# A change to a kernel

A Trainium2 kernel in raw Bass. Each change is traced through the code before it is run; then its result is given, and at the end why.

## The inputs

From the reference program:

~~~python
kernel_name = 'mk_dlrm_tower_d1_rec_r8_3e640b'
~~~

The reference program's inputs, by name, type and shape:

~~~text
dense_ctx: float32 [2048, 16]
ids: int32 [2048, 32]
tbl_0: float32 [1250, 64]
tbl_1: float32 [1250, 64]
tbl_2: float32 [1000, 64]
tbl_3: float32 [12500, 64]
tbl_4: float32 [125000, 64]
tbl_5: float32 [1250, 64]
tbl_6: float32 [1000, 64]
tbl_7: float32 [1250, 64]
tbl_8: float32 [1250, 64]
tbl_9: float32 [125000, 64]
tbl_10: float32 [1000, 64]
tbl_11: float32 [12500, 64]
tbl_12: float32 [1000, 64]
tbl_13: float32 [1000, 64]
tbl_14: float32 [125000, 64]
tbl_15: float32 [1000, 64]
tbl_16: float32 [1000, 64]
tbl_17: float32 [12500, 64]
tbl_18: float32 [1250, 64]
tbl_19: float32 [1000, 64]
tbl_20: float32 [12500, 64]
tbl_21: float32 [1000, 64]
tbl_22: float32 [1250, 64]
tbl_23: float32 [1000, 64]
tbl_24: float32 [1000, 64]
tbl_25: float32 [1000, 64]
tbl_26: float32 [1250, 64]
tbl_27: float32 [1250, 64]
tbl_28: float32 [12500, 64]
tbl_29: float32 [12500, 64]
tbl_30: float32 [1000, 64]
tbl_31: float32 [1000, 64]
W_top1: float32 [512, 512]
b_top1: float32 [512]
W_top2: float32 [512, 256]
b_top2: float32 [256]
W_top3: float32 [256, 1]
L0_rec_kernel: float32 [64, 496, 64]
~~~

## The kernel

This version passes the check below.

~~~python
from contextlib import ExitStack
import numpy as np
import concourse.bass as bass
from concourse import mybir
F32 = mybir.dt.float32
F32R = mybir.dt.float32r
I32 = mybir.dt.int32
U32 = mybir.dt.uint32
ALU = mybir.AluOpType
ACT = mybir.ActivationFunctionType
BATCH, FIELDS, DIM, DENSE = 2048, 32, 64, 16
H1, H2 = 512, 256
PAIRS = FIELDS * (FIELDS - 1) // 2
PHASES = FIELDS // 2
N = 256
SUBS = N // 128
TILES = BATCH // N
K_COLS = PAIRS * DIM
PIECE = 1024
PIECES = K_COLS // PIECE
K_LOADS = (PIECES + 1) // 2
Z_BLOCKS = (PAIRS + DENSE) // 128
H1_BLOCKS, H2_BLOCKS = H1 // 128, H2 // 128
MLP_STEPS = H1_BLOCKS + H2_BLOCKS + 1
MLP_AT = {n + 1: n for n in range(MLP_STEPS)}
STAGE_SLOTS = 8
MOVING_SLOTS = 4
T_SLOTS = 2
PROD_SLOTS = 4
SUM_LAG = 3
K_SLOTS = 5
def plan():
    k_order, at = [], {}
    for m in range(PHASES):
        at[(2 * m, 2 * m + 1)] = len(k_order) * DIM
        k_order.append((2 * m, 2 * m + 1))
        for k in ([m - 1] if m % 2 else []) + list(range(m - m % 2)):
            for c in (2 * m, 2 * m + 1):
                for r in (2 * k, 2 * k + 1):
                    at[(r, c)] = len(k_order) * DIM
                    k_order.append((r, c))
    items = []
    for m in range(PHASES):
        if m % 2:
            chunks = [(at[(2 * m - 2, c)], 2 * DIM, c) for c in (2 * m, 2 * m + 1)]
            chunks += [(at[(2 * n, 2 * n + 1)], DIM, 2 * n + 1) for n in (m - 1, m)]
            items.append({"m": m, "k": m - 1, "tail": m // 2, "chunks": chunks})
        for k in range(0, m - 1, 2):
            chunks = [(at[(2 * kk, c)], 2 * DIM, c) for kk in (k, k + 1) for c in (2 * m, 2 * m + 1)]
            items.append({"m": m, "k": k, "tail": None, "chunks": chunks})
    def pair_row(r, c):
        return r * (FIELDS - 1) - r * (r - 1) // 2 + c - r - 1
    z_rows = [None] * (PAIRS + DENSE)
    per_bank = 2 * len(items) // Z_BLOCKS
    for i, item in enumerate(items):
        bank, s = divmod(i, per_bank)
        for q, (_, columns, c) in enumerate(item["chunks"]):
            row = 128 * (2 * bank + s % 2) + 32 * q + 2 * (s // 2)
            if columns == DIM:
                z_rows[row] = pair_row(c - 1, c)
                z_rows[row + 1] = PAIRS + 2 * item["tail"] + q - 2
            else:
                k = item["k"] + (q // 2 if item["tail"] is None else 0)
                z_rows[row] = pair_row(2 * k, c)
                z_rows[row + 1] = pair_row(2 * k + 1, c)
    assert sorted(z_rows) == list(range(PAIRS + DENSE))
    return [pair_row(r, c) for r, c in k_order], items, z_rows
HALVES = (slice(0, 64), slice(64, 128))
K_ORDER, ITEM_LIST, Z_ROWS = plan()
ITEMS = len(ITEM_LIST)
Z_BANKS = Z_BLOCKS // 2
ITEMS_PER_BANK = ITEMS // Z_BANKS
FIRST_ITEM = [next(i for i, x in enumerate(ITEM_LIST) if x["m"] >= m) for m in range(PHASES)]
LAST_ITEM = [max(i for i, x in enumerate(ITEM_LIST) if m in {c // 2 for _, _, c in x["chunks"]})
             for m in range(PHASES)]
LAST_USE = [max(i for i, x in enumerate(ITEM_LIST) if k in (x["k"], x["k"] + 1))
            for k in range(PHASES)]
TAIL_ITEM = [i for i, x in enumerate(ITEM_LIST) if x["tail"] is not None]
EARLY = 4
PREPARE = {i: [] for i in range(ITEMS + 1)}
for _p in range(EARLY, PHASES):
    PREPARE[max(LAST_ITEM[_p - MOVING_SLOTS] + 1, FIRST_ITEM[_p] - 6, 2 * _p - 7)].append((0, _p))
for _p in range(EARLY - 1):
    PREPARE[FIRST_ITEM[PHASES - 1] + 2 + 2 * _p].append((1, _p))
PREPARE[ITEMS].append((1, EARLY - 1))
FIRST_EARLY = 2
PREPARE_FIRST = {i: [] for i in range(ITEMS + 1)}
for _p in range(FIRST_EARLY, PHASES):
    PREPARE_FIRST[max(LAST_ITEM[_p - MOVING_SLOTS] + 1 if _p >= MOVING_SLOTS else 0,
                      FIRST_ITEM[_p] - min(6, _p // 2))].append((0, _p))
for _i in PREPARE:
    PREPARE_FIRST[_i] += [x for x in PREPARE[_i] if x[0]]
def last_piece(i):
    return max(col + width - 1 for col, width, _ in ITEM_LIST[i]["chunks"]) // PIECE
K_LEAD = 14
K_AHEAD = 3
K_EARLY = {-2: 5, -1: 3, 0: 1, FIRST_ITEM[2]: 2, FIRST_ITEM[3]: 2, FIRST_ITEM[4]: 1,
           FIRST_ITEM[5]: 1, FIRST_ITEM[6]: 1, FIRST_ITEM[7]: 1}
K_LOWER_AT = {i: [] for i in range(-2, ITEMS)}
_place = [i for i, n in K_EARLY.items() for _ in range(n)]
for _piece in range(len(_place), PIECES):
    _first = next(i for i in range(ITEMS) if last_piece(i) >= _piece)
    _place.append(max(_place[-1], _first - K_LEAD))
K_UPPER_AT = {i: [] for i in range(-2, ITEMS)}
for _piece in range(PIECES):
    K_LOWER_AT[_place[_piece]].append(_piece)
    K_UPPER_AT[_place[max(0, _piece - K_AHEAD)]].append(_piece)
K_POOL_AT = {7 + n: [piece] for n, piece in enumerate(range(12, PIECES - 3, 2))}
K_POOL_AT[PHASES - 1] = [PIECES - 3, PIECES - 1]
POOL_PIECES = [piece for pieces in K_POOL_AT.values() for piece in pieces]
assert not any(piece % 2 for piece in POOL_PIECES)
def pool_prepares(last):
    return sum(piece <= last for piece in POOL_PIECES)
def wait_count(engine, semaphore, count):
    if isinstance(count, int) and count <= 0:
        return
    engine.wait_ge(semaphore, count)
def dlrm_tower(nc, ids, tables, kernel, w1, b1, w2, b2, w3, dense, sel_in, ident_in, y_out):
    ctx = ExitStack()
    with ctx:
        def sb(name, shape, dt=F32):
            return ctx.enter_context(nc.sbuf_tensor(name, shape, dt))
        def sem(name):
            return ctx.enter_context(nc.semaphore(name))
        def prod_slot(i):
            return prod[:, i // 2 % (PROD_SLOTS // 2), :, i % 2, :]
        k_halves = sb("k_halves", [128, K_COLS], F32R)
        stage = sb("stage", [128, STAGE_SLOTS, SUBS, 2 * DIM])
        e_t = sb("e_t", [128, PHASES, N])
        moving = sb("moving", [128, MOVING_SLOTS, 2, 2, N], F32R)
        prod = sb("prod", [128, PROD_SLOTS // 2, 4, 2, N])
        k_raw = sb("k_raw", [128, K_SLOTS - 1, PIECE])
        w1_sb = k_raw[:, 0:2, :].rearrange("p a (b n) -> p (a b) n", n=H1)
        w2_sb = k_raw[:, 2].rearrange("p (b n) -> p b n", n=H2)
        z_sb = sb("z_sb", [128, Z_BLOCKS, N])
        h1_sb = sb("h1_sb", [128, H1_BLOCKS, N])
        k_slot = [k_raw[:, s, :] for s in range(K_SLOTS - 1)] + [h1_sb[:].rearrange("p b n -> p (b n)")]
        y_sb = h1_sb[0:1, 0, :]
        h2_sb = sb("h2_sb", [128, H2_BLOCKS, N])
        w3_sb = sb("w3_sb", [128, H2_BLOCKS])
        b1_sb = sb("b1_sb", [128, H1_BLOCKS])
        b2_sb = sb("b2_sb", [128, H2_BLOCKS])
        sel = sb("sel", [128, 94])
        ident = sb("ident", [128, 128])
        idx = sb("idx", [128, 2, 32], I32)
        t_ps = ctx.enter_context(nc.psum_tensor("t_ps", [128, T_SLOTS, 4, N], F32))
        z_ps = ctx.enter_context(nc.psum_tensor("z_ps", [128, Z_BANKS, 2, N], F32))
        e_ps = ctx.enter_context(nc.psum_tensor("e_ps", [128, 512], F32))
        mlp_ps = ctx.enter_context(nc.psum_tensor("mlp_ps", [128, 512], F32))
        ident_loaded = sem("ident_loaded")
        sel_loaded = sem("sel_loaded")
        mlp_weights_loaded = sem("mlp_weights_loaded")
        k_loaded = [sem(f"k_loaded{s}") for s in range(K_SLOTS)]
        k_rounded = sem("k_rounded")
        k_prepared = sem("k_prepared")
        k_prepared_pool = sem("k_prepared_pool")
        idx_loaded = [sem(f"idx_loaded{h}") for h in range(2)]
        first_idx_loaded = sem("first_idx_loaded")
        gathered = [sem(f"gathered{s}") for s in range(STAGE_SLOTS)]
        transposed = sem("transposed")
        upper_ready = sem("upper_ready")
        lower_ready = sem("lower_ready")
        moving_ready = sem("moving_ready")
        dense_loaded = [sem(f"dense_loaded{s}") for s in range(2)]
        half_formed = sem("half_formed")
        half_multiplied = sem("half_multiplied")
        items_summed = sem("items_summed")
        z_stored = sem("z_stored")
        mlp_formed = sem("mlp_formed")
        mlp_stored = sem("mlp_stored")
        y_written = sem("y_written")
        slots_granted = sem("slots_granted")
        def all_tiles(engine, tile):
            tile(0, True, False)
            with engine.Fori(1, TILES - 1) as t:
                tile(t, False, False)
            tile(TILES - 1, False, True)
        def wait_for_k(engine, piece):
            engine.wait_ge(k_prepared, piece + 1 - pool_prepares(piece))
            wait_count(engine, k_prepared_pool, pool_prepares(piece))
        def k_lower(tensor_tensor, prepared, piece):
            here, there = HALVES[piece % 2], HALVES[1 - piece % 2]
            cols = slice(piece * PIECE, (piece + 1) * PIECE)
            tensor_tensor(k_halves[there, cols], k_slot[piece // 2 % K_SLOTS][here],
                          k_halves[here, cols], ALU.subtract).then_inc(prepared, 1)
        block = ctx.enter_context(nc.Block())
        @block.gpsimd
        def _(pool):
            half_pairs = PHASES // 2
            def load_idx(t, half):
                for s in range(STAGE_SLOTS):
                    wait_count(pool, gathered[s], (t * 2 + half - 1) * 64)
                pool.dma_start(idx[:, half, :], ids[t, half]).then_inc(idx_loaded[half], 16)
            def tile(t, first, last):
                for p in range(PHASES):
                    half = p // half_pairs
                    if p % half_pairs == 0:
                        if first and half == 0:
                            pool.wait_ge(first_idx_loaded, 16)
                        else:
                            pool.wait_ge(idx_loaded[half], (t + half) * 16)
                    wait_count(pool, transposed, t * PHASES + p - STAGE_SLOTS + 1)
                    pool.sem_inc(slots_granted, 1)
                    for field in range(2):
                        for sub in range(SUBS):
                            column = (p % half_pairs) * 4 + 2 * field + sub
                            pool.indirect_dma_start(
                                stage[:, p % STAGE_SLOTS, sub, field * DIM:(field + 1) * DIM], None,
                                tables[2 * p + field],
                                bass.IndirectOffsetOnAxis(
                                    ap=idx[:, half, column:column + 1].bitcast(U32), axis=0),
                            ).then_inc(gathered[p % STAGE_SLOTS], 16)
                    if p == half_pairs - 1:
                        load_idx(t, 1)
                    if first:
                        for piece in K_POOL_AT.get(p, []):
                            pool.wait_ge(k_rounded, piece + 1)
                            k_lower(nc.gpsimd.tensor_tensor, k_prepared_pool, piece)
                    if p == PHASES - 1 and not last:
                        load_idx(t + 1, 0)
            all_tiles(pool, tile)
        @block.sync
        def _(sp):
            def load_k(load):
                if load >= K_SLOTS:
                    wait_for_k(sp, 2 * (load - K_SLOTS) + 1)
                partitions = 128 if 2 * load + 1 < PIECES else 64
                sp.dma_start(k_slot[load % K_SLOTS][0:partitions], kernel[load, 0:partitions]
                             ).then_inc(k_loaded[load % K_SLOTS], 16)
            def after_piece(piece):
                if piece % 2 and piece // 2 + K_SLOTS < K_LOADS:
                    load_k(piece // 2 + K_SLOTS)
                if piece == PIECES - 1:
                    wait_for_k(sp, piece)
                    for to, source in ((w1_sb, w1), (w2_sb, w2), (w3_sb[:], w3), (b1_sb[:], b1),
                                       (b2_sb[:], b2)):
                        sp.dma_start(to, source).then_inc(mlp_weights_loaded, 16)
            def load_dense(t, tail):
                i = TAIL_ITEM[tail]
                wait_count(sp, items_summed, t * ITEMS + i - PROD_SLOTS + 1)
                sp.dma_start(prod_slot(i)[DIM:DIM + 1, 2:4, :], dense[t, tail]
                             ).then_inc(dense_loaded[tail % 2], 16)
            def tile(t, first, last):
                for i in range(ITEMS):
                    if first:
                        for piece in K_LOWER_AT[i]:
                            after_piece(piece)
                    if i + 1 in TAIL_ITEM:
                        load_dense(t, TAIL_ITEM.index(i + 1))
                if not last:
                    load_dense(t + 1, 0)
            sp.dma_start(ident[:], ident_in).then_inc(ident_loaded, 16)
            load_k(0)
            load_k(1)
            sp.dma_start(sel[:], sel_in).then_inc(sel_loaded, 16)
            for load in range(2, K_SLOTS):
                load_k(load)
            load_dense(0, 0)
            for piece in K_LOWER_AT[-2] + K_LOWER_AT[-1]:
                after_piece(piece)
            all_tiles(sp, tile)
        @block.tensor
        def _(pe):
            def transpose_pair(t, p):
                g = t * PHASES + p
                uses = 2 * t + p // STAGE_SLOTS + 1
                pe.wait_ge(gathered[p % STAGE_SLOTS], uses * 64)
                wait_count(pe, upper_ready, g)
                for sub in range(SUBS):
                    last = nc.tensor.transpose(e_ps[:, sub * 128:(sub + 1) * 128],
                                               stage[:, p % STAGE_SLOTS, sub, :], ident[:])
                last.then_inc(transposed, 1)
            def form(t, i, first):
                item = ITEM_LIST[i]
                if first:
                    wait_for_k(pe, last_piece(i))
                pe.wait_ge(moving_ready, t * PHASES + item["m"] + 1)
                for q, (col, width, c) in enumerate(item["chunks"]):
                    if q % 2 == 0:
                        wait_count(pe, half_multiplied, 2 * (t * ITEMS + i - T_SLOTS) + q // 2 + 1)
                    for half in range(2):
                        last = nc.tensor.matmul(
                            t_ps[0:width, i % T_SLOTS, q, :], k_halves[:, col:col + width],
                            moving[:, (c // 2) % MOVING_SLOTS, c % 2, half, :],
                            start=(half == 0), stop=(half == 1))
                    if q % 2:
                        last.then_inc(half_formed, 1)
            def sum_two(t, i):
                bank, s = divmod(i, ITEMS_PER_BANK)
                selector = slice(30 - s, 62 - s)
                start, stop = s == 0, s == ITEMS_PER_BANK - 2
                two = prod[:, i // 2 % (PROD_SLOTS // 2)]
                pe.wait_ge(half_multiplied, 2 * (t * ITEMS + i + 2))
                tails = [ITEM_LIST[i + j]["tail"] for j in range(2)]
                for tail in tails:
                    if tail is not None:
                        pe.wait_ge(dense_loaded[tail % 2],
                                   (t * (len(TAIL_ITEM) // 2) + tail // 2 + 1) * 16)
                if start:
                    wait_count(pe, z_stored, (t - 1) * Z_BANKS + bank + 1)
                for q in range(4):
                    if q < 2 or tails == [None, None]:
                        last = nc.tensor.matmul(z_ps[32 * q:32 * q + 32, bank], sel[:, selector],
                                                two[:, q], start=start, stop=stop)
                        continue
                    out = z_ps[32 * q:32 * q + 32, bank]
                    if start:
                        nc.tensor.matmul(out.rearrange("p j (a n) -> p (j a) n", n=128), sel[:, 62:94],
                                         ident[:].unsqueeze(1).to_broadcast([128, 2 * SUBS, 128]),
                                         start=True, stop=False)
                    for j, tail in enumerate(tails):
                        rows = 128 if tail is None else DIM + 1
                        last = nc.tensor.matmul(out[:, j, :], sel[0:rows, selector],
                                                two[0:rows, q, j, :], start=False,
                                                stop=stop and j == 1)
                last.then_inc(items_summed, 2)
            def mlp_step(t, n, final=False):
                if n == 0:
                    pe.wait_ge(mlp_weights_loaded, 5 * 16)
                    pe.wait_ge(z_stored, (t + 1) * Z_BANKS)
                elif final:
                    stored = n if n in (H1_BLOCKS, MLP_STEPS - 1) else n - 1
                    wait_count(pe, mlp_stored, t * MLP_STEPS + stored)
                else:
                    pe.wait_ge(mlp_stored, t * MLP_STEPS + n)
                ps = e_ps if final and n % 2 else mlp_ps
                if n < H1_BLOCKS:
                    out, source, blocks = ps[:, 0:N], z_sb, Z_BLOCKS
                    weights = w1_sb[:, :, n * 128:(n + 1) * 128]
                elif n < MLP_STEPS - 1:
                    j = n - H1_BLOCKS
                    out, source, blocks = ps[:, 0:N], h1_sb, H1_BLOCKS
                    weights = w2_sb[:, :, j * 128:(j + 1) * 128]
                else:
                    out, source, blocks = ps[0:1, 0:N], h2_sb, H2_BLOCKS
                    weights = w3_sb[:].unsqueeze(2)
                for b in range(blocks):
                    last = nc.tensor.matmul(out, weights[:, b, :], source[:, b, :], start=(b == 0),
                                            stop=(b == blocks - 1))
                last.then_inc(mlp_formed, 1)
            def tile(t, first, last):
                for i in range(ITEMS + 1):
                    for ahead, p in (PREPARE_FIRST if first else PREPARE)[i]:
                        if not (last and ahead):
                            transpose_pair(t + ahead, p)
                    if i < ITEMS:
                        form(t, i, first)
                        if i == 0 and not first:
                            sum_two(t - 1, ITEMS - 2)
                        elif i % 2 and i > 1:
                            sum_two(t, i - SUM_LAG)
                        if i in MLP_AT and not first:
                            mlp_step(t - 1, MLP_AT[i])
            pe.wait_ge(ident_loaded, 16)
            for p in range(FIRST_EARLY):
                transpose_pair(0, p)
            pe.wait_ge(sel_loaded, 16)
            all_tiles(pe, tile)
            sum_two(TILES - 1, ITEMS - 2)
            pe.wait_ge(upper_ready, TILES * PHASES)
            for n in range(MLP_STEPS):
                mlp_step(TILES - 1, n, final=True)
        @block.vector
        def _(dve):
            def prepare_k(i):
                for piece in K_LOWER_AT[i]:
                    if piece not in POOL_PIECES:
                        dve.wait_ge(k_rounded, piece + 1)
                        k_lower(nc.vector.tensor_tensor, k_prepared, piece)
            def e_lower(t, p):
                dve.wait_ge(upper_ready, t * PHASES + p + 1)
                for field, here in enumerate(HALVES):
                    done = nc.vector.tensor_tensor(
                        moving[here, p % MOVING_SLOTS, field, 1, :], e_t[here, p, :],
                        moving[here, p % MOVING_SLOTS, field, 0, :], ALU.subtract)
                done.then_inc(lower_ready, 1)
            def multiply(t, i):
                item = ITEM_LIST[i]
                k, slot, target = item["k"], i % T_SLOTS, prod_slot(i)
                wait_count(dve, items_summed, t * ITEMS + i - PROD_SLOTS + 1)
                for h in range(2):
                    dve.wait_ge(half_formed, 2 * (t * ITEMS + i) + h + 1)
                    if h == 0 or item["tail"] is None:
                        nc.vector.tensor_tensor(
                            target[:, 2 * h:2 * h + 2, :], t_ps[:, slot, 2 * h:2 * h + 2, :],
                            e_t[:, k + h:k + h + 1, :].to_broadcast([128, 2, N]), ALU.mult
                        ).then_inc(half_multiplied, 1)
                    else:
                        nc.vector.tensor_tensor(
                            target[0:DIM, 2:4, :], t_ps[0:DIM, slot, 2:4, :], e_t[0:DIM, k:k + 2, :],
                            ALU.mult).then_inc(half_multiplied, 1)
            def prepare(t, i, first, last):
                for ahead, p in (PREPARE_FIRST if first else PREPARE)[i]:
                    if not (last and ahead):
                        e_lower(t + ahead, p)
            def tile(t, first, last):
                for i in range(ITEMS):
                    if first:
                        prepare(t, i, first, last)
                        prepare_k(i)
                    multiply(t, i)
                    if not first:
                        prepare(t, i, first, last)
                prepare(t, ITEMS, first, last)
            for p in range(FIRST_EARLY):
                prepare_k(p - FIRST_EARLY)
                e_lower(0, p)
            all_tiles(dve, tile)
        @block.scalar
        def _(act):
            def k_upper(piece):
                load = piece // 2
                act.wait_ge(k_loaded[load % K_SLOTS], (load // K_SLOTS + 1) * 16)
                here = HALVES[piece % 2]
                nc.scalar.copy(k_halves[here, piece * PIECE:(piece + 1) * PIECE],
                               k_slot[load % K_SLOTS][here]).then_inc(k_rounded, 1)
            def e_upper(t, p):
                act.wait_ge(transposed, t * PHASES + p + 1)
                if not isinstance(t, int) or t > 0:
                    act.wait_ge(half_multiplied, 2 * ((t - 1) * ITEMS + LAST_USE[p] + 1))
                nc.scalar.copy(e_t[:, p, :], e_ps[:, 0:N])
                before = t if p >= MOVING_SLOTS else t - 1
                wait_count(act, half_formed, 2 * (before * ITEMS + LAST_ITEM[p - MOVING_SLOTS] + 1))
                for field, here in enumerate(HALVES):
                    done = nc.scalar.copy(moving[here, p % MOVING_SLOTS, field, 0, :],
                                          e_ps[here, 0:N])
                done.then_inc(upper_ready, 1)
            def e_across(t, p):
                act.wait_ge(lower_ready, t * PHASES + p + 1)
                for field, here in enumerate(HALVES):
                    done = nc.scalar.copy(moving[HALVES[1 - field], p % MOVING_SLOTS, field],
                                          moving[here, p % MOVING_SLOTS, field])
                done.then_inc(moving_ready, 1)
            def store_z(t, bank):
                act.wait_ge(items_summed, t * ITEMS + (bank + 1) * ITEMS_PER_BANK)
                nc.scalar.copy(z_sb[:, 2 * bank:2 * bank + 2, :], z_ps[:, bank]).then_inc(z_stored, 1)
            def mlp_step(t, n, final=False):
                act.wait_ge(mlp_formed, t * MLP_STEPS + n + 1)
                ps = e_ps if final and n % 2 else mlp_ps
                if n < H1_BLOCKS:
                    nc.scalar.activation(h1_sb[:, n, :], ps[:, 0:N], ACT.Relu,
                                         bias=b1_sb[:, n:n + 1]).then_inc(mlp_stored, 1)
                elif n < MLP_STEPS - 1:
                    j = n - H1_BLOCKS
                    nc.scalar.activation(h2_sb[:, j, :], ps[:, 0:N], ACT.Relu,
                                         bias=b2_sb[:, j:j + 1]).then_inc(mlp_stored, 1)
                else:
                    nc.scalar.copy(y_sb, ps[0:1, 0:N]).then_inc(mlp_stored, 1)
                    act.wait_ge(mlp_stored, (t + 1) * MLP_STEPS)
                    act.dma_start(y_out[t], y_sb).then_inc(y_written, 16)
            def tile(t, first, last):
                waiting = []
                for i in range(ITEMS + 1):
                    now = [(t + ahead, p) for ahead, p in (PREPARE_FIRST if first else PREPARE)[i]
                           if not (last and ahead)]
                    for which in now:
                        e_upper(*which)
                        if first and i < ITEMS:
                            e_across(*which)
                    bank, s = divmod(i - SUM_LAG + 1, ITEMS_PER_BANK)
                    if s == 0 and bank > 0:
                        store_z(t, bank - 1)
                    if i == ITEMS and not last:
                        store_z(t, Z_BANKS - 1)
                    for which in waiting:
                        e_across(*which)
                    waiting = [] if first and i < ITEMS else now
                    if first and i < ITEMS:
                        for piece in K_UPPER_AT[i]:
                            k_upper(piece)
                    if i in MLP_AT and not first:
                        mlp_step(t - 1, MLP_AT[i])
                for which in waiting:
                    e_across(*which)
                if not first:
                    act.wait_ge(y_written, t * 16)
            act.dma_start(idx[:, 0, :], ids[0, 0]).then_inc(first_idx_loaded, 16)
            for p in range(FIRST_EARLY):
                for piece in K_UPPER_AT[p - FIRST_EARLY]:
                    k_upper(piece)
                e_upper(0, p)
                e_across(0, p)
            all_tiles(act, tile)
            store_z(TILES - 1, Z_BANKS - 1)
            for n in range(MLP_STEPS):
                mlp_step(TILES - 1, n, final=True)
            act.wait_ge(y_written, TILES * 16)
def kernel(**inputs):
    import concourse.bacc as bacc
    from concourse.bass_utils import run_bass_kernel_spmd
    nc = bacc.Bacc("TRN2", target_bir_lowering=False, num_devices=1)
    arrays = {}
    def give(name, array):
        array = np.ascontiguousarray(array)
        arrays[name] = array
        return nc.dram_tensor(name, array.shape, mybir.dt.from_np(array.dtype),
                              kind="ExternalInput").ap()
    ids = np.asarray(inputs["ids"]).reshape(TILES, SUBS, 128, 2, PHASES // 2, 2)
    ids = give("ids_in", ids.transpose(0, 3, 2, 4, 5, 1).reshape(TILES, 2, 128, 32))
    tables = [give(f"table_{f}", inputs[f"tbl_{f}"]) for f in range(FIELDS)]
    k = np.asarray(inputs["L0_rec_kernel"])[:, K_ORDER, :].reshape(DIM, PIECES, PIECE)
    k = np.concatenate([k, k[:, :2 * K_LOADS - PIECES]], axis=1).transpose(1, 0, 2)
    k = give("kernel_in", k.reshape(K_LOADS, 2 * DIM, PIECE))
    w1 = give("w1_in", np.asarray(inputs["W_top1"])[Z_ROWS].reshape(Z_BLOCKS, 128, H1).transpose(1, 0, 2))
    b1 = give("b1_in", np.asarray(inputs["b_top1"]).reshape(H1_BLOCKS, 128).T)
    w2 = give("w2_in", np.asarray(inputs["W_top2"]).reshape(H1_BLOCKS, 128, H2).transpose(1, 0, 2))
    b2 = give("b2_in", np.asarray(inputs["b_top2"]).reshape(H2_BLOCKS, 128).T)
    w3 = give("w3_in", np.asarray(inputs["W_top3"]).reshape(H2_BLOCKS, 128).T)
    dense = np.asarray(inputs["dense_ctx"]).reshape(TILES, N, DENSE // 2, 2)
    dense = give("dense_in", dense.transpose(0, 2, 3, 1).reshape(TILES, DENSE // 2, 1, 2, N))
    sel = np.zeros((128, 94), np.float32)
    sel[0:64, 30] = 1.0
    sel[64:128, 31] = 1.0
    sel = give("sel_in", sel)
    ident = give("ident_in", np.eye(128, dtype=np.float32))
    y = nc.dram_tensor("y_out", (TILES, 1, N), F32, kind="ExternalOutput").ap()
    dlrm_tower(nc, ids, tables, k, w1, b1, w2, b2, w3, dense, sel, ident, y)
    result = run_bass_kernel_spmd(nc, [arrays], core_ids=[0])
    return result.results[0]["y_out"].reshape(BATCH, 1)
~~~

## The check

Each version is built for the chip and then run in the instruction-level simulator with its race detector on. The run must end, and the outputs must be finite and agree with the reference within bounds. A version can fail by a data race, a semaphore race, a deadlock, NaN or inf, wrong values, a read of memory that it has not written, or a refusal by the build. The simulator fills memory that was never written with NaN and refuses most reads of bytes that still belong to an earlier tile.

## Change 1, to the kernel above

~~~diff
--- before.py
+++ after.py
@@ -23,12 +23,12 @@
 H1_BLOCKS, H2_BLOCKS = H1 // 128, H2 // 128
 MLP_STEPS = H1_BLOCKS + H2_BLOCKS + 1
 MLP_AT = {n + 1: n for n in range(MLP_STEPS)}
-STAGE_SLOTS = 8
+STAGE_SLOTS = 4
 MOVING_SLOTS = 4
 T_SLOTS = 2
-PROD_SLOTS = 4
-SUM_LAG = 3
-K_SLOTS = 5
+PROD_SLOTS = 6
+SUM_LAG = 5
+K_SLOTS = 4
 def plan():
     k_order, at = [], {}
     for m in range(PHASES):
@@ -183,13 +183,19 @@
             cols = slice(piece * PIECE, (piece + 1) * PIECE)
             tensor_tensor(k_halves[there, cols], k_slot[piece // 2 % K_SLOTS][here],
                           k_halves[here, cols], ALU.subtract).then_inc(prepared, 1)
+        def summed_before(t, i):
+            slots, pair = PROD_SLOTS // 2, i // 2
+            if pair >= slots:
+                return t * ITEMS + 2 * (pair - slots + 1)
+            before = max(k for k in range(ITEMS // 2) if k % slots == pair)
+            return (t - 1) * ITEMS + 2 * (before + 1)
         block = ctx.enter_context(nc.Block())
         @block.gpsimd
         def _(pool):
             half_pairs = PHASES // 2
             def load_idx(t, half):
                 for s in range(STAGE_SLOTS):
-                    wait_count(pool, gathered[s], (t * 2 + half - 1) * 64)
+                    wait_count(pool, gathered[s], (t * 2 + half - 1) * (half_pairs // STAGE_SLOTS) * 64)
                 pool.dma_start(idx[:, half, :], ids[t, half]).then_inc(idx_loaded[half], 16)
             def tile(t, first, last):
                 for p in range(PHASES):
@@ -237,7 +243,7 @@
                         sp.dma_start(to, source).then_inc(mlp_weights_loaded, 16)
             def load_dense(t, tail):
                 i = TAIL_ITEM[tail]
-                wait_count(sp, items_summed, t * ITEMS + i - PROD_SLOTS + 1)
+                wait_count(sp, items_summed, summed_before(t, i))
                 sp.dma_start(prod_slot(i)[DIM:DIM + 1, 2:4, :], dense[t, tail]
                              ).then_inc(dense_loaded[tail % 2], 16)
             def tile(t, first, last):
@@ -263,7 +269,7 @@
         def _(pe):
             def transpose_pair(t, p):
                 g = t * PHASES + p
-                uses = 2 * t + p // STAGE_SLOTS + 1
+                uses = t * (PHASES // STAGE_SLOTS) + p // STAGE_SLOTS + 1
                 pe.wait_ge(gathered[p % STAGE_SLOTS], uses * 64)
                 wait_count(pe, upper_ready, g)
                 for sub in range(SUBS):
@@ -347,8 +353,11 @@
                         form(t, i, first)
                         if i == 0 and not first:
                             sum_two(t - 1, ITEMS - 2)
-                        elif i % 2 and i > 1:
+                        elif i % 4 == 1 and i > 1:
                             sum_two(t, i - SUM_LAG)
+                            sum_two(t, i - SUM_LAG + 2)
+                        elif i == ITEMS - 1:
+                            sum_two(t, ITEMS - 4)
                         if i in MLP_AT and not first:
                             mlp_step(t - 1, MLP_AT[i])
             pe.wait_ge(ident_loaded, 16)
@@ -377,7 +386,7 @@
             def multiply(t, i):
                 item = ITEM_LIST[i]
                 k, slot, target = item["k"], i % T_SLOTS, prod_slot(i)
-                wait_count(dve, items_summed, t * ITEMS + i - PROD_SLOTS + 1)
+                wait_count(dve, items_summed, summed_before(t, i))
                 for h in range(2):
                     dve.wait_ge(half_formed, 2 * (t * ITEMS + i) + h + 1)
                     if h == 0 or item["tail"] is None:
@@ -457,7 +466,7 @@
                         e_upper(*which)
                         if first and i < ITEMS:
                             e_across(*which)
-                    bank, s = divmod(i - SUM_LAG + 1, ITEMS_PER_BANK)
+                    bank, s = divmod(i - 2, ITEMS_PER_BANK)
                     if s == 0 and bank > 0:
                         store_z(t, bank - 1)
                     if i == ITEMS and not last:
~~~

### Trace

1. The hunks in order.
 - Constants: `STAGE_SLOTS` 8→4, `PROD_SLOTS` 4→6, `SUM_LAG` 3→5, `K_SLOTS` 5→4. These resize `stage`, `prod`, `k_raw`, `k_slot` and the lists `gathered`, `k_loaded`.
 - `summed_before(t, i)` is new and gives an `items_summed` target.
 - `load_idx`: the factor `half_pairs // STAGE_SLOTS` enters the `gathered` wait.
 - `load_dense`: waits `summed_before`.
 - `transpose_pair`: `uses` counts `PHASES // STAGE_SLOTS` per tile.
 - PE tile: sums are issued two at a time at `i % 4 == 1`, plus one at `ITEMS - 1`.
 - `multiply`: waits `summed_before`.
 - ACT tile: `i - SUM_LAG + 1` becomes `i - 2`.

2. Space. Per partition `stage` goes from 8192 to 4096 bytes, `prod` from 16384 to 24576 and `k_raw` from 16384 to 12288. The net is 0 bytes. `w1_sb` uses `k_raw[:, 0:2]` and `w2_sb` uses `k_raw[:, 2]`; with three slots, index 2 is the last one, so every view exists. `k_slot` becomes three of these plus `h1_sb`.

3. Counts from `plan()`. Odd m gives 1+(m-1)/2 items and even m gives m/2, so `ITEMS` is 64, two banks of 32. `PIECES` is 31 and `K_LOADS` is 16. `TAIL_ITEM` is 0, 2, 6, 12, 20, 30, 42, 56.

4. Are gathers still counted correctly? Each slot serves 4 pairs per tile. PE waits `uses = 4t + p//4 + 1`: t=0, p=0 gives 64; p=4 gives 128; t=1, p=0 gives 320, the fifth use. Pool waits `transposed >= 16t + p - 3` before refilling, and pair p-4 is the previous occupant. Use u+1 of a slot is therefore issued only after the transpose that waited for all of use u, so no later increment can complete an earlier count.

5. Is `idx` overwritten while gathers read it? For half 1 of tile t, the wait is 2t·2·64, all four uses of every earlier tile. For half 0 of tile t+1 it is (2t+1)·2·64, which includes both uses made by half 0 of tile t. Both reach the last gather that reads that half, and step 4 makes the counts unambiguous.

6. Does the K ring still turn with four slots? `load_k(load)` waits for pieces through 2(load-4)+1, exactly the previous occupant. `K_UPPER_AT[-2]` holds pieces 0 to 7, which are loads 0 to 3, all issued up front. Pieces 8 to 10 at -1 need loads 4 and 5, hence pieces through 3; DVE lowers 0 to 4 in its first `prepare_k(-2)`, before anything there waits on ACT's later work. Pieces 12, 13 at i=1 need load 6 and pieces through 5, lowered at -1. Pieces 14, 15 at i=2 need load 7 and pieces through 7, also lowered at -1. Piece 16 at i=4 needs load 8 and pieces through 9, lowered at i=1. In the tail, load 15 needs pieces through 23, placed at i=33, while piece 30 is rounded at i=41. No cycle appears.

7. Can Pool's shorter stage ring withhold its pieces? Piece 12 follows p=7, which now needs `transposed >= 4`; pair 3 is transposed at i=1, while the piece is first needed by SP's `load_k(10)` at i=4 and first used by PE's `form` at item 25. Piece 14 needs 5 transposes (pair 4, i=2). Piece 26 at p=14 needs 11 (pair 10, i=20) and is used near item 54. Pieces 28 and 30 need 12 (pair 11, i=25). Conversely, p=13's gather follows piece 22, rounded at ACT i=25, and pair 13 is transposed at i=36. This closes.

8. MLP weights overwrite slots 0 to 2 only after `wait_for_k(sp, 30)`. Load 15 lies in slot 3, which is `h1_sb`; the first `h1_sb` result follows `mlp_formed`, which follows `mlp_weights_loaded`. Ordered.

9. Is every pair summed once? i=5 sums 0 and 2; i=9 sums 4 and 6; i=33 sums 28 and 30; i=37 sums 32 and 34; i=61 sums 56 and 58; i=63 (63%4 is 3, so the last branch is reached) sums 60; the next tile's i=0, or the tail call, sums 62. At i=1 no branch fires. The order is ascending, so `start` at 0 and 32 and `stop` at 30 and 62 still frame each bank.

10. Does the three-slot `prod` reuse match its waits? Pair q goes to slot q%3 within the tile. Item 6 (pair 3) waits 2: pair 0 summed. Item 10 (pair 5) waits 6: pair 2, summed at i=9. Item 62 (pair 31) waits 58: pair 28 is summed at i=61, bringing the count to 58. At a tile change 32 is not a multiple of 3: pair 0 waits (t-1)·64+62 for pair 30, pair 1 waits t·64 for pair 31, pair 2 waits (t-1)·64+60 for pair 29. All three name the true previous occupant, and for t=0 the counts are -2, 0 and -4, which `wait_count` skips.

11. Could those waits lock? Item 4j+2 needs item 4j-4's sum and item 4j+4 needs 4j-2's, both issued at PE i=4j+1, before `form` of either. Those sums need products through item 4j-1, and `form(4j+1)` already waited for that item. Item 2 of the next tile needs sum 62, issued at i=0 after `form(0)`. No cycle.

12. Dense rows: tail 2 (item 6) waits 2, after the sum that consumed tail 0; tail 3 (item 12) waits 8, after pair 1 consumed tail 1. So each of the two `dense_loaded` semaphores has one load in flight. Item 30's load waits 26, supplied at PE i=29; SP has already handled `after_piece(21)` at i=29, and piece 23 comes at i=33. The tail product writes only `target[0:DIM, 2:4, :]`, leaving row 64 to the DMA.

13. `store_z`: with the old lag, `i - SUM_LAG + 1` was also i-2, so bank 0 is stored at i=34, after the sums at i=33 bring the count to 32. Bank 1 at i=64 awaits sum 62, whose preceding `form(0)` needs only pairs 0 and 1 of the next tile, crossed over earlier. PE's bank restart still waits on `z_stored`, so the PSUM bank is not touched by PE and ACT together; the Trainium skill's PSUM page makes such sharing an error.

14. Forecast: no fault found. The riskiest access is the tile-crossing write of `prod` slot 0 over pair 30, closed by `return (t - 1) * ITEMS + 2 * (before + 1)`. The build should accept it and the results should agree.

Verdict before the run: it passes the check (chance of passing: 93 in 100).

### Result

The version passed the check.

## Why change 1 passed

A near version failed with a data race:

~~~text
RaceCondition: Single-core race (core 0)
WRITE(prod) without proper synchronization with prior op WRITE(prod) which is DVE instruction #179, but this WRITE is only synchronized with DVE instructions through #175. The current op is SDMA packets on HWDGE queue of SP (qSPDynamicHW) engines 0,1 (#31 on engine 0).
Prior Instruction I-5080 : DVE TensorTensor wait:S[half_formed]>=122 out=[dt.float32@prod_set+1024:[[6144, 128], [512, 2], [1, 256]]] in=[dt.float32@t_ps_set+512:[[2048, 128], [1, 512]], dt.float32@e_t_set+1792:[[4096, 128], [0, 2], [1, 256]]] op=AluOpType.mult  update:S[half_multiplied]++1
[cut]
~~~

From that version to this one (the hunks that bear on the fault; 4 others are left out):

~~~diff
--- before.py
+++ after.py
@@ -184,4 +184,10 @@
             tensor_tensor(k_halves[there, cols], k_slot[piece // 2 % K_SLOTS][here],
                           k_halves[here, cols], ALU.subtract).then_inc(prepared, 1)
+        def summed_before(t, i):
+            slots, pair = PROD_SLOTS // 2, i // 2
+            if pair >= slots:
+                return t * ITEMS + 2 * (pair - slots + 1)
+            before = max(k for k in range(ITEMS // 2) if k % slots == pair)
+            return (t - 1) * ITEMS + 2 * (before + 1)
         block = ctx.enter_context(nc.Block())
         @block.gpsimd
@@ -238,5 +244,5 @@
             def load_dense(t, tail):
                 i = TAIL_ITEM[tail]
-                wait_count(sp, items_summed, t * ITEMS + i - PROD_SLOTS + 1)
+                wait_count(sp, items_summed, summed_before(t, i))
                 sp.dma_start(prod_slot(i)[DIM:DIM + 1, 2:4, :], dense[t, tail]
                              ).then_inc(dense_loaded[tail % 2], 16)
@@ -381,5 +387,5 @@
                 item = ITEM_LIST[i]
                 k, slot, target = item["k"], i % T_SLOTS, prod_slot(i)
-                wait_count(dve, items_summed, t * ITEMS + i - PROD_SLOTS + 1)
+                wait_count(dve, items_summed, summed_before(t, i))
                 for h in range(2):
                     dve.wait_ge(half_formed, 2 * (t * ITEMS + i) + h + 1)
~~~

It holds because each write to the `prod` ring, now three pair-slots, waits for the sum that read the slot's real previous occupant. A tile has 32 pairs and 32 is not a multiple of 3, so at a tile change slot 0 was last used by pair 30 (items 60 and 61). `return (t - 1) * ITEMS + 2 * (before + 1)` gives 62 for tile 1, reached only after `sum_two(t, ITEMS - 4)` has read that slot.

The near version used `t * ITEMS + i - PROD_SLOTS + 1`. For tile 1, item 0, that is 59; sums count in twos, so 60 met it, meaning only products through item 59. Its message fits: the unordered DVE write waits `half_formed>=122`, which is 2·60+1+1, item 60's second half, at `prod` offset 1024, slot 0, chunk 2. The colliding SP write is likely `load_dense(1, 0)`; the message does not name its source line. The rule comes from the code.

The starting kernel had the same formula with two pair-slots: 61, hence 62, and 32 divides by 2. That protected it. `multiply` carried the same short wait and also moved to `summed_before`; a DVE failure there was not run.

On a chip. No chip run of this version is shown, and a pass in the simulator leaves that open.

The trace in hindsight. The forecast was right. Step 10 decided it: previous occupants 30, 31 and 29 with waits 62, 64 and 60 recount correctly, and the near version's race lies exactly at that crossing. Step 7 is loose, not false, where it says piece 26 is "used near item 54": item 54 does use it, but the first use is item 53, since the piece starts at pair 416 and item 53 covers pairs 411 to 418, so `last_piece(53)` is already 26. The margin over pair 10's transpose at i=20 remains. The other counts recount correctly, among them the gather counts in step 4, the K ring in step 6 and the sum order in step 9. The pass settles, in the simulator, the lock questions of steps 6, 7 and 11.

To carry over. When a ring's slot count changes and a tile's uses no longer divide by it, recompute for the first uses of the next tile which use last held each slot, and check every writer's wait, DMA and engine alike, against that use.
